# Start-up of a two-layer recurrent kernel: load order and queues, split second-layer weight load, later seeding of layer 1, and first-step tile order

A Trainium2 kernel in raw Bass, reviewed for correctness before it was run.

## The reference

~~~python
import numpy as np
import jax
import jax.numpy as jnp
def _softmax(x, axis=-1):
    return jax.nn.softmax(x, axis=axis)
def _gelu(x):
    return jax.nn.gelu(x, approximate=True)
def _silu(x):
    return jax.nn.silu(x)
def _sigmoid(x):
    return jax.nn.sigmoid(x)
def _layernorm(x, axis=-1, eps=1e-05):
    m = jnp.mean(x, axis=axis, keepdims=True)
    v = jnp.var(x, axis=axis, keepdims=True)
    return (x - m) / jnp.sqrt(v + eps)
def _scatter_add(tgt, idx, src, axis=0):
    return tgt.at[idx].add(src)
def _segment_sum(src, seg, n):
    return jax.ops.segment_sum(src, seg, n)
kernel_name = 'mk_cond_resid_d2_seqx_r2_10ffca'
def setup_inputs(seed: int=0):
    np.random.seed(seed)
    _w = jnp.asarray
    def _rec_inputs():
        import jax
        import jax.numpy as jnp
        _rk = jax.random.key(seed)
        x = -7.109e-05 + 0.9999 * jax.random.normal(jax.random.fold_in(_rk, 1), (8, 1024, 512), jnp.float32)
        _lenS = 1024 - jax.random.randint(jax.random.fold_in(_rk, 7), (8,), 0, max(1, 1024 // 4) + 1, jnp.int32)
        _lenS2 = 1024 - jax.random.randint(jax.random.fold_in(_rk, 8), (8,), 0, max(1, 1024 // 4) + 1, jnp.int32)
        cond_1024 = -0.00356592 + 0.997978 * jax.random.normal(jax.random.fold_in(_rk, 11), (8, 512), jnp.float32)
        return (x, cond_1024)
    x, cond_1024 = _rec_inputs()
    def _L0_cond_setup():
        import jax, jax.numpy as jnp
        import numpy as np
        import math
        N, T, D, H = (128, 256, 512, 512)
        key = jax.random.key(seed)
        k1, k2, k3, k4 = jax.random.split(key, 4)
        x = jax.random.normal(k1, (N, T, D), dtype=jnp.float32)
        h0 = jax.random.normal(k2, (N, H), dtype=jnp.float32)
        Wx = jax.random.normal(k3, (D, H), dtype=jnp.float32) / math.sqrt(D)
        Wh = jax.random.normal(k4, (H, H), dtype=jnp.float32) / math.sqrt(H)
        b = jnp.zeros((H,), dtype=jnp.float32)
        return {'x': x, 'h0': h0, 'Wx': Wx, 'Wh': Wh, 'b': b}
    _L0_cond_all = _L0_cond_setup()
    _L0_cond_in = {k: v for k, v in _L0_cond_all.items() if k in ('Wx', 'Wh', 'b')}
    del _L0_cond_all
    def _L1_cond_setup():
        import jax, jax.numpy as jnp
        import numpy as np
        N, T, D, H = (128, 256, 512, 512)
        key = jax.random.key(seed)
        k1, k2, k3, k4 = jax.random.split(key, 4)
        x = jax.random.normal(k1, (N, T, D), dtype=jnp.float32)
        h0 = jax.random.normal(k2, (N, H), dtype=jnp.float32)
        Wx = jax.random.normal(k3, (D, H), dtype=jnp.float32) / np.sqrt(D)
        Wh = jax.random.normal(k4, (H, H), dtype=jnp.float32) / np.sqrt(H)
        b = jnp.zeros((H,), dtype=jnp.float32)
        return {'x': x, 'h0': h0, 'Wx': Wx, 'Wh': Wh, 'b': b}
    _L1_cond_all = _L1_cond_setup()
    _L1_cond_in = {k: v for k, v in _L1_cond_all.items() if k in ('Wx', 'Wh', 'b')}
    del _L1_cond_all
    return {'x': x, 'cond_1024': cond_1024, 'L0_cond_Wx': _L0_cond_in['Wx'], 'L0_cond_Wh': _L0_cond_in['Wh'], 'L0_cond_b': _L0_cond_in['b'], 'L1_cond_Wx': _L1_cond_in['Wx'], 'L1_cond_Wh': _L1_cond_in['Wh'], 'L1_cond_b': _L1_cond_in['b']}
def reference(x, cond_1024, L0_cond_Wx, L0_cond_Wh, L0_cond_b, L1_cond_Wx, L1_cond_Wh, L1_cond_b):
    import jax
    import jax.numpy as jnp
    def _L0_cond_ref(x, h0, Wx, Wh, b):
        import jax, jax.numpy as jnp
        import numpy as np
        import math
        N, T, D, H = (128, 256, 512, 512)
        xW = jnp.einsum('ntd,dh->nth', x, Wx) + b
        def step(h_prev, xw_t):
            h_next = jnp.tanh(h_prev @ Wh + xw_t)
            return (h_next, h_next)
        _, hs = jax.lax.scan(step, h0, jnp.swapaxes(xW, 0, 1))
        return jnp.swapaxes(hs, 0, 1)
    def _L1_cond_ref(x, h0, Wx, Wh, b):
        import jax, jax.numpy as jnp
        import numpy as np
        N, T, D, H = (128, 256, 512, 512)
        xW = jnp.einsum('ntd,dh->tnh', x, Wx) + b
        def step(h, xw_t):
            h_next = jnp.tanh(h @ Wh + xw_t)
            return (h_next, h_next)
        _, hs = jax.lax.scan(step, h0, xW)
        return jnp.swapaxes(hs, 0, 1)
    x = x + _L0_cond_ref(x, cond_1024, L0_cond_Wx, L0_cond_Wh, L0_cond_b)
    x = x + _L1_cond_ref(x, cond_1024, L1_cond_Wx, L1_cond_Wh, L1_cond_b)
    return x
_drawn_inputs = setup_inputs
def setup_inputs(seed=0):
    import zlib
    import numpy as np
    out = dict(_drawn_inputs(seed))
    spreads = {'L0_cond_b': (0.0, 0.1), 'L1_cond_b': (0.0, 0.1)}
    factors = {}
    for name, (base, spread) in spreads.items():
        noise = np.random.default_rng([zlib.crc32(name.encode()), seed]).standard_normal(out[name].shape)
        drawn = base * np.exp(spread * noise) if base else spread * noise
        out[name] = jnp.asarray(drawn.astype(out[name].dtype))
    for name, factor in factors.items():
        out[name] = (out[name] * factor).astype(out[name].dtype)
    return out
~~~

## The kernel before

This version passed the check below.

~~~python
from contextlib import ExitStack
import numpy as np
import concourse.bass as bass
from concourse import mybir
F32 = mybir.dt.float32
BF16 = mybir.dt.bfloat16
ALU = mybir.AluOpType
ACT = mybir.ActivationFunctionType
AX = mybir.AxisListType
P = 128
B, T, D = 8, 1024, 512
KC = D // P
KB = (2, 2)
PARTS = 3
QG = 4
S4 = 4
ROWS = S4 * B
COLS = KC * B
GRP = S4 * COLS
NG = T // S4
BANK = 512
DMA = 16
RING = 8
HALF = 4 * (P + B)
LAG = RING - 1
WARM = (10, 3, 3)
IDLE = 3
PARTED = RING
FIRST = 1
AFTER = T // RING
LAYERS = (0, 1)
PIECES = (slice(0, KC - 1), slice(KC - 1, KC))
HALVES = (slice(0, KC // 2), slice(KC // 2, KC))
def number(l, s):
    n = s - LAG * l
    return n if 0 <= n < T else None
ORDER = [(l, n) for s in range(T + LAG) for l in LAYERS if (n := number(l, s)) is not None]
STEP_AT = {step: i + 1 for i, step in enumerate(ORDER)}
PROJECT = (((0, 3), (1, 0)), ((1, 1), (1, 2)), ((1, 3), (0, 0)), ((0, 1), (0, 2)))
BLOCKS = ((0, 1, 2), (1, 0, 2), (2, 1, 3), (3, 1, 2))
LOWEST = (0, 0, 1, 1)
def build(nc, x, h_init, weights, out):
    ctx = ExitStack()
    with ctx:
        def sb(name, shape, dt=F32):
            return ctx.enter_context(nc.sbuf_tensor(name, shape, dt))
        def psum(name):
            return ctx.enter_context(nc.psum_tensor(name, [P, BANK], F32))
        def sem(name):
            return ctx.enter_context(nc.semaphore(name))
        def upper(ap):
            return ap.bitcast(BF16).rearrange("p (n two) -> p n two", two=2)[:, :, 1]
        wx = [sb(f"wx{l}", [P, KC, D]) for l in LAYERS]
        wh = [sb(f"wh{l}", [P, KC, D]) for l in LAYERS]
        bias = [sb(f"bias{l}", [P, P]) for l in LAYERS]
        wh_rest = [sb(f"wh_rest{l}", [P, KB[l] * D]) for l in LAYERS]
        wh_part = [sb(f"wh_part{l}", [P, PARTS, KB[l] * D], BF16) for l in LAYERS]
        zeros = sb("zeros", [P, BANK], BF16)
        table = sb("table", [P, 1])
        ones = sb("ones", [P, P])
        mask = sb("mask", [P, P])
        h_first = sb("h_first", [P, COLS])
        h = [sb(f"h{l}", [P, 2 * HALF + B]) for l in LAYERS]
        z = [[sb(f"z{l}_{i}", [P, COLS]) for i in range(2)] for l in LAYERS]
        zt = [[sb(f"zt{l}_{i}", [P, P]) for i in range(2)] for l in LAYERS]
        x_pe, x_dve, x_mid, x_out = ([sb(f"{name}{j}", [P, GRP]) for j in range(2)]
                                     for name in ("x_pe", "x_dve", "x_mid", "x_out"))
        ps_xw = [[psum(f"ps_xw{l}_{i}") for i in range(2)] for l in LAYERS]
        ps_rec = [[psum(f"ps_rec{l}_{i}") for i in range(2)] for l in LAYERS]
        s_wx0 = [sem(f"wx0_loaded{i}") for i in range(2)]
        s_wx1 = sem("wx1_loaded")
        s_wh0 = [sem(f"wh0_loaded{i}") for i in range(2)]
        s_wh1 = sem("wh1_loaded")
        s_wrest = [sem(f"wh_rest{l}_made") for l in LAYERS]
        s_wpart = [sem(f"wh_part{l}_made") for l in LAYERS]
        s_bias = [sem(f"bias{l}_loaded") for l in LAYERS]
        s_zeros = sem("zeros_made")
        s_ones = sem("ones_made")
        s_mask = sem("mask_made")
        s_marked = sem("banks_marked")
        s_clear = sem("cleared")
        s_first = sem("h_first_loaded")
        s_hinit = sem("h_first_placed")
        s_hrest = sem("h_first_rest")
        x_first = [sem(f"x_first{j}") for j in range(2)]
        s_seed = sem("first_banks_seeded")
        seed0_done = [sem(f"seed0_done{j}") for j in range(2)]
        proj_done = [sem(f"proj{l}_done") for l in LAYERS]
        begun = [sem(f"begun{l}") for l in LAYERS]
        rec_done = sem("rec_done")
        zt_done = [sem(f"zt{l}_done") for l in LAYERS]
        z_done = [sem(f"z{l}_done") for l in LAYERS]
        rest_done = [sem(f"rest{l}_done") for l in LAYERS]
        split_done = [[sem(f"split{l}_done{j}") for j in range(2)] for l in LAYERS]
        mid_done = sem("mid_done")
        out_done = sem("out_done")
        x_pe_loaded = [sem(f"x_pe_loaded{j}") for j in range(2)]
        x_dve_loaded = [sem(f"x_dve_loaded{j}") for j in range(2)]
        out_free = [sem(f"out_free{j}") for j in range(2)]
        h_done = [sem(f"h_done{j}") for j in range(2)]
        def counted(l, s):
            return LAG - LAG % S4 <= s < T + LAG if l else 0 <= s < T
        def h_count(l, n, piece=1):
            s = n + LAG * l
            steps = [(m, t) for t in range(s - s % S4, s + 1) for m in LAYERS if counted(m, t)]
            return h_done[s // S4 % 2], 2 * steps.index((l, s)) + piece + 1
        def is_whole(l, n):
            return n >= T - LAG if l else n < PARTED
        def is_split(l, n):
            return n < T - 1 and not is_whole(l, n + 1)
        def pieces(l, n):
            return HALVES if is_whole(l, n) else PIECES
        def zt_count(l, n, piece=1):
            if l:
                return n + 1 + (max(n - (T - LAG), 0) + piece if is_whole(l, n) else 0)
            return 2 * n + piece + 1 if is_whole(l, n) else n + 1 + PARTED
        def z_count(l, n, piece):
            return 2 * (n if l else n - PARTED) + piece + 1
        def split_count(l, n):
            s = n + LAG * l
            return split_done[l][s // S4 % 2], s % S4 + 1
        block = ctx.enter_context(nc.Block())
        def window(n):
            w = n % RING
            return w // 4 * HALF + w % 4 * P + (32 if w % 4 == 3 else 0), B * ((n + 1) % 4)
        def h_step(l, n):
            at, _ = window(n)
            return h[l][:, at:at + P].rearrange("p (k r) -> p k r", r=ROWS)
        def h_of(l, n):
            off = window(n)[1]
            return h_step(l, n)[:, :, off:off + B]
        def rows_of_h(l, n):
            at = window(n - 1)[1]
            return zt[l][n % 2][:, :].rearrange("p (k r) -> p k r", r=ROWS)[:, :, at:at + B]
        def h_bits(l, n):
            at, _ = window(n)
            return h[l][:, at:at + P].bitcast(BF16).rearrange("p (k r two) -> p k r two", r=ROWS, two=2)[:, :, :, 1]
        def h_cols(n, part):
            at = BLOCKS[(n + 1) % S4][part] * B
            return slice(at, at + B)
        def x_of(xs, n):
            return xs[n // S4 % 2][:, :].rearrange("p (k s b) -> p s k b", s=S4, b=B)[:, n % S4]
        def rest(eng, l, n, part):
            step, to, of, tiles = h_step(l, n), h_cols(n, part), h_cols(n, part - 1), slice(0, KB[l])
            return eng.tensor_tensor(step[:, tiles, to], step[:, tiles, of], h_bits(l, n)[:, tiles, of], ALU.subtract)
        @block.sync
        def _(sp):
            def load(xs, loaded, c):
                sp.dma_start(xs[c % 2][:, :], x[:, c, :]).then_inc(loaded[c % 2], DMA)
            tiles = HALVES[0]
            sp.dma_start(wx[0][:, tiles, :], weights[0][0][:, tiles, :]).then_inc(s_wx0[0], DMA)
            sp.dma_start(x_pe[0][:, :], x[:, 0, :]).then_inc(x_first[0], DMA)
            sp.dma_start(wh[0][:, tiles, :], weights[0][1][:, tiles, :]).then_inc(s_wh0[0], DMA)
            sp.dma_start(x_pe[1][:, :], x[:, 1, :]).then_inc(x_first[1], DMA)
            for c in range(2):
                load(x_dve, x_dve_loaded, c)
            sp.wait_ge(proj_done[0], 1)
            load(x_pe, x_pe_loaded, 2)
            for e in s_wh0:
                sp.wait_ge(e, DMA)
            sp.dma_start(wh[1][:, :, :], weights[1][1]).then_inc(s_wh1, DMA)
            sp.dma_start(wx[1][:, :, :], weights[1][0]).then_inc(s_wx1, DMA)
            for c in range(1, NG + 4):
                if 3 <= c + 1 < NG:
                    sp.wait_ge(proj_done[0], c)
                    load(x_pe, x_pe_loaded, c + 1)
                if c >= 4:
                    sp.wait_ge(out_done, S4 * (c - 3))
                    sp.dma_start(out[:, c - 4, :], x_out[c % 2][:, :]).then_inc(out_free[c % 2], DMA)
                if 2 <= c < NG:
                    sp.wait_ge(mid_done, c - 1)
                    load(x_dve, x_dve_loaded, c)
            for e in out_free:
                sp.wait_ge(e, NG // 2 * DMA)
        @block.tensor
        def _(pe):
            def rows(bank, g):
                return bank[32 * g:32 * g + 32, 0:P]
            def project(l, c, k):
                src = (x_mid if l else x_pe)[c % 2][:, k * ROWS:(k + 1) * ROWS]
                for g in range(QG):
                    mm = pe.matmul(rows(ps_xw[l][c % 2], g), src, wx[l][:, k, g * P:(g + 1) * P], start=False,
                                   stop=False, skip_group_check=True, tile_position=(0, 32 * g))
                if k == KC - 1:
                    mm.then_inc(proj_done[l], 1)
            def in_parts(l, n):
                return 0 if is_whole(l, n) else KB[l]
            def recur_whole(l, n):
                if l or n:
                    pe.wait_ge(*h_count(l, n - 1, 0))
                else:
                    pe.wait_ge(s_hinit, 2)
                    pe.wait_ge(begun[0], 1)
                for k in range(in_parts(l, n), KC):
                    if (l, n) == (0, 0):
                        pe.wait_ge(s_wh0[k // 2], DMA)
                    elif k == pieces(l, n - 1)[1].start:
                        pe.wait_ge(*h_count(l, n - 1))
                    for g in range(QG):
                        mm = pe.matmul(rows(ps_rec[l][n % 2], g), h_step(l, n - 1)[:, k, :],
                                       wh[l][:, k, g * P:(g + 1) * P], start=False,
                                       stop=k == KC - 1 and not in_parts(l, n), skip_group_check=True,
                                       tile_position=(0, 32 * g))
                if not in_parts(l, n):
                    mm.then_inc(rec_done, 1)
            def recur_parts(l, n):
                if not in_parts(l, n):
                    return
                pe.wait_ge(*split_count(l, n - 1))
                for k in range(KB[l]):
                    for i in range(PARTS):
                        for g in range(QG):
                            at = k * D + g * P
                            mm = pe.matmul(rows(ps_rec[l][n % 2], g), h_bits(l, n - 1)[:, k, :],
                                           wh_part[l][:, i, at:at + P], start=False,
                                           stop=k == KB[l] - 1 and i == PARTS - 1, skip_group_check=True,
                                           tile_position=(0, 32 * g))
                mm.then_inc(rec_done, 1)
            def projection(s, half):
                l, k = PROJECT[s % S4][half]
                c = (s - S4) // S4 if l else (s + 6) // S4
                if 0 <= c < NG or l == 0 and s < T:
                    if k == 0 and l == 0:
                        pe.wait_ge(seed0_done[c % 2], 1)
                    if k == 0 and (l, c) == (1, 0):
                        pe.wait_ge(s_wx1, DMA)
                    if k == 0 and l == 1 and c in (0, NG - 1):
                        pe.wait_ge(mid_done, c + 1)
                    project(l, c, k)
            def slot(s):
                if s < T:
                    recur_parts(0, s)
                if s == 0:
                    pe.wait_ge(x_first[1], DMA)
                    for k in range(KC - 1):
                        project(0, 1, k)
                projection(s, 0)
                if (n := number(1, s)) is not None:
                    if n == 0:
                        pe.wait_ge(s_wh1, DMA)
                        pe.wait_ge(s_wpart[1], PARTS * KB[1])
                    recur_whole(1, n)
                    recur_parts(1, n)
                    if T + LAG - S4 <= s < T + LAG - 1:
                        warm(ps_rec[0][0], IDLE)
                projection(s, 1)
                if s < T:
                    recur_whole(0, s + 1)
            def turn(r):
                for s in range(RING * r, RING * (r + 1)):
                    slot(s)
            def warm(bank, rounds):
                for i in range(rounds):
                    for g in range(QG):
                        pe.matmul(bank[32 * g:32 * g + 32, :], zeros[:, 0:ROWS], zeros[:, :], start=True, stop=False,
                                  skip_group_check=True, tile_position=(0, 32 * g))
            pe.wait_ge(s_zeros, 1)
            for bank in (*ps_xw[0], *ps_xw[1], *ps_rec[0], *ps_rec[1]):
                for g in range(QG):
                    mm = pe.matmul(rows(bank, g), zeros[:, 0:ROWS], zeros[:, 0:P], start=True, stop=False,
                                   skip_group_check=True, tile_position=(0, 32 * g))
            mm.then_inc(s_marked, 1)
            warm(ps_rec[1][1], WARM[0])
            pe.wait_ge(x_first[0], DMA)
            pe.wait_ge(s_seed, 1)
            for k in range(KC):
                pe.wait_ge(s_wx0[k // 2], DMA)
                project(0, 0, k)
                if k % 2:
                    warm(ps_rec[1][1], WARM[k // 2 + 1])
            recur_whole(0, 0)
            for r in range(FIRST):
                turn(r)
            pe.wait_ge(s_wpart[0], PARTS * KB[0])
            with pe.Fori(0, AFTER - FIRST, 1):
                turn(FIRST)
            turn(AFTER)
        @block.scalar
        def _(act):
            def seed(l, c):
                return act.activation(ps_xw[l][c % 2][:, 0:P], bias[l][:, :], ACT.Copy)
            def begin(l, n):
                c, t = n // S4, n % S4
                if t == 0:
                    act.wait_ge(proj_done[l], c + 1)
                act.activation(ps_rec[l][n % 2][:, 0:P], ps_xw[l][c % 2][:, 0:P], ACT.Copy,
                               scale=mask[:, 32 * t:32 * t + 1]).then_inc(begun[l], 1)
            def tanh(l, n):
                for i, tiles in enumerate(pieces(l, n)):
                    if is_whole(l, n):
                        act.wait_ge(zt_done[l], zt_count(l, n, i))
                        src = rows_of_h(l, n)
                    else:
                        act.wait_ge(z_done[l], z_count(l, n, i))
                        src = z[l][n % 2][:, :].rearrange("p (k b) -> p k b", k=KC)
                    act.activation(h_of(l, n)[:, tiles, :], src[:, tiles, :], ACT.Tanh).then_inc(h_count(l, n)[0], 1)
            def slot(s):
                last = [(l, s - 1 - LAG * l) for l in LAYERS if counted(l, s - 1)]
                for l in LAYERS:
                    if (n := number(l, s)) is not None:
                        tanh(l, n)
                    if l == 1 and s % S4 == 0 and s:
                        done, count = h_count(*last[-1])
                        act.sem_inc(done, -count)
                    if l == 0 and s % S4 == 1 and 2 <= (c := (s + 7) // S4) < NG:
                        act.wait_ge(x_pe_loaded[c % 2], DMA * (c // 2))
                    if (n := number(l, s + 2)) is not None and n >= 2:
                        begin(l, n)
                    elif l == 1 and s + 2 == LAG + 1:
                        begin(l, 0)
                        begin(l, 1)
                        act.wait_ge(begun[1], 2)
                    if l == 1 and s < LAG and counted(l, s):
                        act.wait_ge(*h_count(0, s))
                        act.sem_inc(h_done[s // S4 % 2], 2)
                    if l == 0 and s % S4 == 1 and 2 <= (c := (s + 7) // S4) < NG + 2:
                        act.wait_ge(begun[0], S4 * (c - 1))
                        seed(0, c).then_inc(seed0_done[c % 2], 1)
                    if l == 0 and s % S4 == 1 and 2 <= (c := (s + 3) // S4) < NG + 2:
                        act.sem_inc(seed0_done[c % 2], -1)
                    if l == 1 and s % S4 == 2 and 2 <= (c := s // S4) < NG:
                        act.wait_ge(begun[1], S4 * (c - 1))
                        seed(1, c)
            tiles = HALVES[1]
            act.dma_start(wx[0][:, tiles, :], weights[0][0][:, tiles, :]).then_inc(s_wx0[1], DMA)
            act.dma_start(bias[0][:, :], weights[0][2]).then_inc(s_bias[0], DMA)
            act.dma_start(wh[0][:, tiles, :], weights[0][1][:, tiles, :]).then_inc(s_wh0[1], DMA)
            act.dma_start(bias[1][:, :], weights[1][2]).then_inc(s_bias[1], DMA)
            act.wait_ge(s_zeros, 1)
            act.activation(table[:, :], zeros[:, 0:1], ACT.Tanh)
            act.wait_ge(s_marked, 1)
            for l in LAYERS:
                act.wait_ge(s_bias[l], DMA)
                for c in range(2):
                    seed(l, c).then_inc(s_seed, 1)
                if l == 0:
                    act.wait_ge(s_mask, 1)
                    begin(0, 0)
                    begin(0, 1)
            for s in range(T + LAG):
                slot(s)
        @block.gpsimd
        def _(pool):
            pool.memset(h[1][:, :], 0.0).then_inc(s_clear, 1)
            pool.dma_start(h_first[:, :], h_init).then_inc(s_first, DMA)
            for l in LAYERS:
                for k in range(KB[l]):
                    pool.wait_ge(s_wh0[0] if l == 0 else s_wh1, DMA)
                    at = slice(k * D, (k + 1) * D)
                    full, left = wh[l][:, k, :], wh_rest[l][:, at]
                    pool.tensor_tensor(left, full, upper(full), ALU.subtract).then_inc(s_wrest[l], 1)
                    pool.tensor_copy(wh_part[l][:, 0, at], upper(full)).then_inc(s_wpart[l], 1)
                    pool.wait_ge(s_wrest[l], k + 1)
                    pool.tensor_copy(wh_part[l][:, 1, at], upper(left)).then_inc(s_wpart[l], 1)
                    pool.tensor_tensor(wh_part[l][:, 2, at], left, upper(left), ALU.subtract).then_inc(s_wpart[l], 1)
            for l, n in ORDER:
                if is_split(l, n):
                    pool.wait_ge(rest_done[l], n + 1 if l else n + 2 - PARTED)
                    rest(pool, l, n, 2).then_inc(split_count(l, n)[0], S4 if (l, n) == (0, PARTED - 1) else 1)
        @block.vector
        def _(dve):
            def turn(l, n):
                dve.wait_ge(rec_done, STEP_AT[l, n])
                for tiles in HALVES if is_whole(l, n) else (slice(0, KC),):
                    at = slice(tiles.start * ROWS, tiles.stop * ROWS)
                    dve.transpose(zt[l][n % 2][:, at], ps_rec[l][n % 2][:, at]).then_inc(zt_done[l], 1)
            def total(l, n):
                if is_whole(l, n):
                    return
                at = LOWEST[n % S4] * B
                dve.wait_ge(zt_done[l], zt_count(l, n))
                for tiles in PIECES:
                    dve.tensor_reduce(z[l][n % 2][:, :].rearrange("p (k b) -> p k b", k=KC)[:, tiles, :],
                                      zt[l][n % 2][:, :].rearrange("p (k r) -> p k r", r=ROWS)[
                                          :, tiles, at:at + PARTS * B].rearrange("p k (i b) -> p k b i", b=B),
                                      AX.X, ALU.add).then_inc(z_done[l], 1)
            def rest_first(l, n):
                if is_split(l, n):
                    dve.wait_ge(*h_count(l, n, 0))
                    rest(dve, l, n, 1).then_inc(rest_done[l], 1)
            def lower(l, n):
                if (n + LAG * l) % S4 == 0 and is_split(l, n - 1):
                    done, count = split_count(l, n - 1)
                    dve.sem_inc(done, -count)
            def sum_mid(n):
                c, t = n // S4, n % S4
                if n >= 2 * S4:
                    dve.wait_ge(out_done, n - 2 * S4 + 1)
                dve.wait_ge(*h_count(0, n))
                add = dve.tensor_tensor(x_of(x_mid, n), x_of(x_dve, n), h_of(0, n), ALU.add)
                if t == S4 - 1:
                    add.then_inc(mid_done, 1)
            def sum_out(n):
                c, t = n // S4, n % S4
                if t == 0 and c >= 2:
                    dve.wait_ge(out_free[c % 2], DMA * (c // 2))
                dve.wait_ge(*h_count(1, n))
                dve.tensor_tensor(x_of(x_out, n), x_of(x_mid, n), h_of(1, n), ALU.add).then_inc(out_done, 1)
            def slot(s):
                n0, n1, before = number(0, s), number(1, s), number(1, s - 1)
                if n0 is not None:
                    turn(0, n0)
                    lower(0, n0)
                    total(0, n0)
                if s % S4 == 0 and (c := s // S4) < NG:
                    dve.wait_ge(x_dve_loaded[c % 2], DMA * (c // 2 + 1))
                if before is not None:
                    sum_out(before)
                if n0 is not None:
                    rest_first(0, n0)
                if n1 is not None:
                    turn(1, n1)
                    lower(1, n1)
                    total(1, n1)
                if n0 is not None:
                    sum_mid(n0)
                if n1 is not None:
                    rest_first(1, n1)
            dve.memset(zeros[:, :], 0.0).then_inc(s_zeros, 1)
            dve.memset(h[0][:, :], 0.0).then_inc(s_clear, 1)
            dve.memset(ones[:, :], 0.0).then_inc(s_ones, 1)
            dve.wait_ge(s_ones, 1)
            for t in range(S4):
                at = (ROWS + B) * t
                dve.memset(ones[:, at:at + B], 1.0).then_inc(s_ones, 1)
            dve.wait_ge(s_ones, 1 + S4)
            dve.transpose(mask[:, :], ones[:, :]).then_inc(s_mask, 1)
            dve.wait_ge(s_clear, 2)
            dve.wait_ge(s_first, DMA)
            for dst in (h_of(0, -1), h_of(1, -1)):
                dve.tensor_copy(dst, h_first[:, :].rearrange("p (k b) -> p k b", k=KC)).then_inc(s_hinit, 1)
            dve.wait_ge(s_hinit, 2)
            rest(dve, 1, -1, 1).then_inc(s_hrest, 1)
            dve.wait_ge(s_hrest, 1)
            rest(dve, 1, -1, 2).then_inc(*split_count(1, -1))
            for s in range(T + LAG + 1):
                slot(s)
def kernel(x, cond_1024, L0_cond_Wx, L0_cond_Wh, L0_cond_b, L1_cond_Wx, L1_cond_Wh, L1_cond_b):
    import concourse.bacc as bacc
    from concourse.bass_utils import run_bass_kernel_spmd
    packed = np.ascontiguousarray
    x, cond = np.asarray(x), np.asarray(cond_1024)
    arrays = {
        "x_t": packed(x.reshape(B, T // S4, S4, QG, KC, 32).transpose(3, 5, 1, 4, 2, 0).reshape(P, T // S4, GRP)),
        "cond_t": packed(cond.reshape(B, QG, KC, 32).transpose(1, 3, 2, 0).reshape(P, COLS)),
    }
    for l, (wx, wh, b) in enumerate(((L0_cond_Wx, L0_cond_Wh, L0_cond_b), (L1_cond_Wx, L1_cond_Wh, L1_cond_b))):
        for name, w in (("wx", wx), ("wh", wh)):
            arrays[f"{name}{l}_in"] = packed(
                np.asarray(w).reshape(QG, KC, 32, D).transpose(0, 2, 1, 3).reshape(P, KC, D))
        arrays[f"b{l}_in"] = packed(np.repeat(np.asarray(b).reshape(QG, P), 32, axis=0))
    nc = bacc.Bacc("TRN2", target_bir_lowering=False, num_devices=1)
    ap = {n: nc.dram_tensor(n, a.shape, mybir.dt.from_np(a.dtype), kind="ExternalInput").ap()
          for n, a in arrays.items()}
    out = nc.dram_tensor("out_t", (P, T // S4, GRP), F32, kind="ExternalOutput").ap()
    build(nc, ap["x_t"], ap["cond_t"], [(ap[f"wx{l}_in"], ap[f"wh{l}_in"], ap[f"b{l}_in"]) for l in (0, 1)], out)
    r = run_bass_kernel_spmd(nc, [arrays], core_ids=[0])
    got = np.asarray(r.results[0]["out_t"])
    return np.ascontiguousarray(
        got.reshape(QG, 32, T // S4, KC, S4, B).transpose(5, 2, 4, 0, 3, 1).reshape(B, T, D))
~~~

## The change

The change shortens the time before the first recurrent step. It spreads the opening loads over the SP and ACT queues in the order they are needed, and takes the initial state off the Pool queue. Layer 1's recurrent weight arrives in two halves, so Pool can begin its bf16 splitting earlier, and that splitting is reordered to match. Layer 1's bias seeding moves behind ACT's first two slots, the first recurrent step consumes weight tiles in the order 2, 3, 0, 1, and one warm-up burst on the tensor engine is dropped.

~~~diff
--- before.py
+++ after.py
@@ -22,9 +22,9 @@
 DMA = 16
 RING = 8
 HALF = 4 * (P + B)
 LAG = RING - 1
-WARM = (10, 3, 3)
+WARM = (10, 3)
 IDLE = 3
 PARTED = RING
 FIRST = 1
 AFTER = T // RING
@@ -69,9 +69,9 @@
         ps_rec = [[psum(f"ps_rec{l}_{i}") for i in range(2)] for l in LAYERS]
         s_wx0 = [sem(f"wx0_loaded{i}") for i in range(2)]
         s_wx1 = sem("wx1_loaded")
         s_wh0 = [sem(f"wh0_loaded{i}") for i in range(2)]
-        s_wh1 = sem("wh1_loaded")
+        s_wh1 = [sem(f"wh1_loaded{i}") for i in range(2)]
         s_wrest = [sem(f"wh_rest{l}_made") for l in LAYERS]
         s_wpart = [sem(f"wh_part{l}_made") for l in LAYERS]
         s_bias = [sem(f"bias{l}_loaded") for l in LAYERS]
         s_zeros = sem("zeros_made")
@@ -149,18 +149,19 @@
                 sp.dma_start(xs[c % 2][:, :], x[:, c, :]).then_inc(loaded[c % 2], DMA)
             tiles = HALVES[0]
             sp.dma_start(wx[0][:, tiles, :], weights[0][0][:, tiles, :]).then_inc(s_wx0[0], DMA)
             sp.dma_start(x_pe[0][:, :], x[:, 0, :]).then_inc(x_first[0], DMA)
+            sp.dma_start(bias[0][:, :], weights[0][2]).then_inc(s_bias[0], DMA)
             sp.dma_start(wh[0][:, tiles, :], weights[0][1][:, tiles, :]).then_inc(s_wh0[0], DMA)
             sp.dma_start(x_pe[1][:, :], x[:, 1, :]).then_inc(x_first[1], DMA)
-            for c in range(2):
-                load(x_dve, x_dve_loaded, c)
+            load(x_dve, x_dve_loaded, 0)
             sp.wait_ge(proj_done[0], 1)
             load(x_pe, x_pe_loaded, 2)
-            for e in s_wh0:
-                sp.wait_ge(e, DMA)
-            sp.dma_start(wh[1][:, :, :], weights[1][1]).then_inc(s_wh1, DMA)
+            sp.dma_start(wh[1][:, tiles, :], weights[1][1][:, tiles, :]).then_inc(s_wh1[0], DMA)
             sp.dma_start(wx[1][:, :, :], weights[1][0]).then_inc(s_wx1, DMA)
+            tiles = HALVES[1]
+            sp.dma_start(wh[1][:, tiles, :], weights[1][1][:, tiles, :]).then_inc(s_wh1[1], DMA)
+            load(x_dve, x_dve_loaded, 1)
             for c in range(1, NG + 4):
                 if 3 <= c + 1 < NG:
                     sp.wait_ge(proj_done[0], c)
                     load(x_pe, x_pe_loaded, c + 1)
@@ -190,17 +191,18 @@
                     pe.wait_ge(*h_count(l, n - 1, 0))
                 else:
                     pe.wait_ge(s_hinit, 2)
                     pe.wait_ge(begun[0], 1)
-                for k in range(in_parts(l, n), KC):
+                tiles = (2, 3, 0, 1) if (l, n) == (0, 0) else range(in_parts(l, n), KC)
+                for k in tiles:
                     if (l, n) == (0, 0):
                         pe.wait_ge(s_wh0[k // 2], DMA)
                     elif k == pieces(l, n - 1)[1].start:
                         pe.wait_ge(*h_count(l, n - 1))
                     for g in range(QG):
                         mm = pe.matmul(rows(ps_rec[l][n % 2], g), h_step(l, n - 1)[:, k, :],
                                        wh[l][:, k, g * P:(g + 1) * P], start=False,
-                                       stop=k == KC - 1 and not in_parts(l, n), skip_group_check=True,
+                                       stop=k == tiles[-1] and not in_parts(l, n), skip_group_check=True,
                                        tile_position=(0, 32 * g))
                 if not in_parts(l, n):
                     mm.then_inc(rec_done, 1)
             def recur_parts(l, n):
@@ -236,9 +238,9 @@
                         project(0, 1, k)
                 projection(s, 0)
                 if (n := number(1, s)) is not None:
                     if n == 0:
-                        pe.wait_ge(s_wh1, DMA)
+                        pe.wait_ge(s_wh1[1], DMA)
                         pe.wait_ge(s_wpart[1], PARTS * KB[1])
                     recur_whole(1, n)
                     recur_parts(1, n)
                     if T + LAG - S4 <= s < T + LAG - 1:
@@ -265,10 +267,9 @@
             pe.wait_ge(s_seed, 1)
             for k in range(KC):
                 pe.wait_ge(s_wx0[k // 2], DMA)
                 project(0, 0, k)
-                if k % 2:
-                    warm(ps_rec[1][1], WARM[k // 2 + 1])
+            warm(ps_rec[1][1], WARM[1])
             recur_whole(0, 0)
             for r in range(FIRST):
                 turn(r)
             pe.wait_ge(s_wpart[0], PARTS * KB[0])
@@ -322,38 +323,38 @@
                         act.wait_ge(begun[1], S4 * (c - 1))
                         seed(1, c)
             tiles = HALVES[1]
             act.dma_start(wx[0][:, tiles, :], weights[0][0][:, tiles, :]).then_inc(s_wx0[1], DMA)
-            act.dma_start(bias[0][:, :], weights[0][2]).then_inc(s_bias[0], DMA)
+            act.dma_start(h_first[:, :], h_init).then_inc(s_first, DMA)
             act.dma_start(wh[0][:, tiles, :], weights[0][1][:, tiles, :]).then_inc(s_wh0[1], DMA)
             act.dma_start(bias[1][:, :], weights[1][2]).then_inc(s_bias[1], DMA)
             act.wait_ge(s_zeros, 1)
             act.activation(table[:, :], zeros[:, 0:1], ACT.Tanh)
             act.wait_ge(s_marked, 1)
-            for l in LAYERS:
-                act.wait_ge(s_bias[l], DMA)
-                for c in range(2):
-                    seed(l, c).then_inc(s_seed, 1)
-                if l == 0:
-                    act.wait_ge(s_mask, 1)
-                    begin(0, 0)
-                    begin(0, 1)
+            act.wait_ge(s_bias[0], DMA)
+            for c in range(2):
+                seed(0, c).then_inc(s_seed, 1)
+            act.wait_ge(s_mask, 1)
+            begin(0, 0)
+            begin(0, 1)
             for s in range(T + LAG):
                 slot(s)
+                if s == 1:
+                    act.wait_ge(s_bias[1], DMA)
+                    for c in range(2):
+                        seed(1, c)
         @block.gpsimd
         def _(pool):
             pool.memset(h[1][:, :], 0.0).then_inc(s_clear, 1)
-            pool.dma_start(h_first[:, :], h_init).then_inc(s_first, DMA)
-            for l in LAYERS:
-                for k in range(KB[l]):
-                    pool.wait_ge(s_wh0[0] if l == 0 else s_wh1, DMA)
-                    at = slice(k * D, (k + 1) * D)
-                    full, left = wh[l][:, k, :], wh_rest[l][:, at]
-                    pool.tensor_tensor(left, full, upper(full), ALU.subtract).then_inc(s_wrest[l], 1)
-                    pool.tensor_copy(wh_part[l][:, 0, at], upper(full)).then_inc(s_wpart[l], 1)
-                    pool.wait_ge(s_wrest[l], k + 1)
-                    pool.tensor_copy(wh_part[l][:, 1, at], upper(left)).then_inc(s_wpart[l], 1)
-                    pool.tensor_tensor(wh_part[l][:, 2, at], left, upper(left), ALU.subtract).then_inc(s_wpart[l], 1)
+            for l, k in ((0, 0), (1, 0), (1, 1), (0, 1)):
+                pool.wait_ge(s_wh0[0] if l == 0 else s_wh1[0], DMA)
+                at = slice(k * D, (k + 1) * D)
+                full, left = wh[l][:, k, :], wh_rest[l][:, at]
+                pool.tensor_tensor(left, full, upper(full), ALU.subtract).then_inc(s_wrest[l], 1)
+                pool.tensor_copy(wh_part[l][:, 0, at], upper(full)).then_inc(s_wpart[l], 1)
+                pool.wait_ge(s_wrest[l], k + 1)
+                pool.tensor_copy(wh_part[l][:, 1, at], upper(left)).then_inc(s_wpart[l], 1)
+                pool.tensor_tensor(wh_part[l][:, 2, at], left, upper(left), ALU.subtract).then_inc(s_wpart[l], 1)
             for l, n in ORDER:
                 if is_split(l, n):
                     pool.wait_ge(rest_done[l], n + 1 if l else n + 2 - PARTED)
                     rest(pool, l, n, 2).then_inc(split_count(l, n)[0], S4 if (l, n) == (0, PARTED - 1) else 1)
~~~

## The check

The check is the build for the chip, then a run in the instruction-level simulator with its race detector on. The run must end, and the outputs must be finite and agree with the reference within bounds. The ways it can end:

A. it passes
B. a data race: two accesses to the same memory (SBUF, PSUM or DRAM) that nothing orders, a PSUM bank conflict among them
C. a semaphore race: a wait that different increments can meet, or an increment or clear that is not ordered with a wait and can change what the wait sees
D. deadlock or hang: instructions wait on each other for ever, whether the build finds the cycle, the simulator stops, or the run times out
E. NaN or inf turns up in an output or on the way
F. wrong values: finite, but they differ from the reference by more than the check allows
G. a read of memory that was never written or still holds another tile's data, or an access out of bounds
H. the build refuses the kernel: no space, an operand or instruction that the hardware rules do not allow, or a check of the builder such as low-precision accumulation
I. the chip stops the program with an error

## The review, before the run

**Layer 1 seeds (least trusted).** `seed(1, c)` now runs after `slot(1)` on ACT and increments nothing. `s_seed` therefore ends at 2, not 4, and its only wait is `pe.wait_ge(s_seed, 1)`.
- The first PE write to `ps_xw[1][0]` after the marking pass is `project(1, 0, 0)`, in slot 4's second half. It waits on `mid_done` >= 1.
- That increment comes from `sum_mid(3)` on DVE, which waits on `h_count(0, 3)`, that is, on `tanh(0, 3)`. ACT issues this tanh in slot 3, after the seeds, and ACT is a strict FIFO.
- `project(1, 1, ·)` starts in slot 8, later still.
- The old code had no wait for `s_seed` >= 3 either, and the steady-state `seed(1, c)` also carries no increment. The form of ordering is the one that already passed.
- On the other side, `act.wait_ge(s_marked, 1)` orders the marking matmuls before the seeds. `s_bias[1]` is waited on before the read of `bias[1]`.
- ACT's own next reader, `begin(1, 0)` in slot 6, waits on `proj_done[1]`.

**Layer 0 seeds.** `project(0, 1, ·)` follows `recur_whole(0, 0)`, which waits on `begun[0]` >= 1. ACT makes that increment after both layer 0 seeds.

**Split `wh[1]`.** Pool reads tiles 0 and 1, which are exactly `HALVES[0]`, behind `s_wh1[0]`. At n = 0 PE reads tiles 2 and 3, behind `s_wh1[1]`.
- In the last seven steps layer 1 is whole, so PE also reads tiles 0 and 1 without waiting on `s_wh1[0]` itself. It has waited on `s_wpart[1]` >= 6, and Pool produces all six increments after its wait on `s_wh1[0]`. The order holds transitively.
- The two DMAs write disjoint bytes and have separate semaphores.

**Pool order (0,0), (1,0), (1,1), (0,1).** The waits `s_wrest[l]` >= k+1 see 1, 1, 2, 2, each on its own layer's counter. Each `s_wpart` still reaches 6. Slot 7 needs layer 1's count, and the point after turn 0 needs layer 0's. Pool depends on PE only through SP's wait for `proj_done[0]` >= 1, so no cycle forms.

**SP queue.** The dropped waits on `s_wh0` protected no buffer, because `wh[1]` and `wx[1]` are fresh.
- `x_dve[1]` is loaded later but still before its reload at c = 3. That reload waits on `mid_done` >= 2, after DVE has waited for 16 on `x_dve_loaded[1]`.
- `bias[0]` is issued ahead of every SP wait, so ACT cannot be stuck on it.
- `x_pe[0]` is reloaded only after `proj_done[0]` >= 1, as before.

**Initial state.** `h_first` moves to the ACT queue. DVE still waits for `s_first` at 16, and there is one DMA on that semaphore.

**First step order.** The waits are `s_wh0[1]`, `s_wh0[1]`, `s_wh0[0]`, `s_wh0[0]`, matching tiles 2, 3, 0, 1. `stop` falls on `tiles[-1]` = 1. For every other step `tiles` is a range ending at 3, as before. The increment to `rec_done` rides on the last matmul. `s_hinit` >= 2 covers all four state tiles. Only the fp32 summation order of one step changes.

**Warm-up.** `WARM` has two entries and only indices 0 and 1 are used. The remaining burst writes `ps_rec[1][1]`, a bank of its own. ACT first writes that bank in slot 6, after `proj_done[1]`. Written bits stay set, so the later `start=False` matmuls accumulate onto `begin`'s data.

**Build.** Every use of `s_wh1` is now indexed. The extra semaphore brings the total to roughly fifty. The sliced DMA shapes already occur for layer 0.

Nothing changes in the loop counts or in the rotating `h_done` and `split_done` counters.

A 93%, B 2%, C 1.5%, D 1%, E 0.3%, F 0.7%, G 0.5%, H 0.8%, I 0.2%.

Forecast: A

## The result

The version passed the check. It also gave the right result on a Trainium2 chip.

## An earlier try

An earlier version of this change failed with a data race:

~~~text
PsumBankConflict: PSUM bank conflict (core 0): DVE READ(ps_rec0_0) and the earlier PE WRITE(ps_rec0_0) both use PSUM bank 4, partitions 0-31, and nothing orders them: the earlier instruction is PE instruction #133 and engine DVE is only synchronized with PE instructions through #128. Two engines may not access one 2048-byte PSUM bank within the same 32-partition quadrant at the same time, reads included and whether or not their bytes overlap (here partitions 0-31 on PE and 0-127 on DVE): the bank is one single-ported RAM per partition and the hardware does not arbitrate. On trn2 the NEFF runs to completion and NRT reports TRAINIUM_NC_ERROR_TYPE_PSUM_COLLISION (NRT_EXEC_COMPLETED_WITH_ERR, code 1004), a colliding read can return corrupted data and a colliding Activation or DVE write is mostly dropped; measured for every pairing of a PE write, an Activation read or write and a DVE read or write in one block, clean across quadrants and across banks. Order the two with a semaphore wait, or put them on different banks. (neuron-cc's scheduler fences such pairs, in a pass concourse does not run; Tile serializes the accesses to each PSUM bank.)
[cut]
~~~

From that version to this one:

~~~diff
--- before.py
+++ after.py
@@ -23,7 +23,7 @@
 RING = 8
 HALF = 4 * (P + B)
 LAG = RING - 1
-WARM = (10, 3, 3)
+WARM = (10, 3)
 IDLE = 3
 PARTED = RING
 FIRST = 1
@@ -70,7 +70,7 @@
         s_wx0 = [sem(f"wx0_loaded{i}") for i in range(2)]
         s_wx1 = sem("wx1_loaded")
         s_wh0 = [sem(f"wh0_loaded{i}") for i in range(2)]
-        s_wh1 = sem("wh1_loaded")
+        s_wh1 = [sem(f"wh1_loaded{i}") for i in range(2)]
         s_wrest = [sem(f"wh_rest{l}_made") for l in LAYERS]
         s_wpart = [sem(f"wh_part{l}_made") for l in LAYERS]
         s_bias = [sem(f"bias{l}_loaded") for l in LAYERS]
@@ -88,7 +88,6 @@
         proj_done = [sem(f"proj{l}_done") for l in LAYERS]
         begun = [sem(f"begun{l}") for l in LAYERS]
         rec_done = sem("rec_done")
-        half_done = sem("half_done")
         zt_done = [sem(f"zt{l}_done") for l in LAYERS]
         z_done = [sem(f"z{l}_done") for l in LAYERS]
         rest_done = [sem(f"rest{l}_done") for l in LAYERS]
@@ -151,16 +150,17 @@
             tiles = HALVES[0]
             sp.dma_start(wx[0][:, tiles, :], weights[0][0][:, tiles, :]).then_inc(s_wx0[0], DMA)
             sp.dma_start(x_pe[0][:, :], x[:, 0, :]).then_inc(x_first[0], DMA)
+            sp.dma_start(bias[0][:, :], weights[0][2]).then_inc(s_bias[0], DMA)
             sp.dma_start(wh[0][:, tiles, :], weights[0][1][:, tiles, :]).then_inc(s_wh0[0], DMA)
             sp.dma_start(x_pe[1][:, :], x[:, 1, :]).then_inc(x_first[1], DMA)
-            for c in range(2):
-                load(x_dve, x_dve_loaded, c)
+            load(x_dve, x_dve_loaded, 0)
             sp.wait_ge(proj_done[0], 1)
             load(x_pe, x_pe_loaded, 2)
-            for e in s_wh0:
-                sp.wait_ge(e, DMA)
-            sp.dma_start(wh[1][:, :, :], weights[1][1]).then_inc(s_wh1, DMA)
+            sp.dma_start(wh[1][:, tiles, :], weights[1][1][:, tiles, :]).then_inc(s_wh1[0], DMA)
             sp.dma_start(wx[1][:, :, :], weights[1][0]).then_inc(s_wx1, DMA)
+            tiles = HALVES[1]
+            sp.dma_start(wh[1][:, tiles, :], weights[1][1][:, tiles, :]).then_inc(s_wh1[1], DMA)
+            load(x_dve, x_dve_loaded, 1)
             for c in range(1, NG + 4):
                 if 3 <= c + 1 < NG:
                     sp.wait_ge(proj_done[0], c)
@@ -192,31 +192,19 @@
                 else:
                     pe.wait_ge(s_hinit, 2)
                     pe.wait_ge(begun[0], 1)
-                split = HALVES[1].start if is_whole(l, n) else KC
-                for k in range(in_parts(l, n), split):
+                tiles = (2, 3, 0, 1) if (l, n) == (0, 0) else range(in_parts(l, n), KC)
+                for k in tiles:
                     if (l, n) == (0, 0):
                         pe.wait_ge(s_wh0[k // 2], DMA)
                     elif k == pieces(l, n - 1)[1].start:
                         pe.wait_ge(*h_count(l, n - 1))
                     for g in range(QG):
-                        pe.matmul(rows(ps_rec[l][n % 2], g), h_step(l, n - 1)[:, k, :],
-                                  wh[l][:, k, g * P:(g + 1) * P], start=False, stop=False, skip_group_check=True,
-                                  tile_position=(0, 32 * g))
-                if is_whole(l, n):
-                    second_half(l, n)
-            def second_half(l, n):
-                for i, tiles in enumerate(HALVES):
-                    at = slice(tiles.start * ROWS, tiles.stop * ROWS)
-                    for k in range(HALVES[1].start, KC):
-                        if i == 0 and (l, n) == (0, 0):
-                            pe.wait_ge(s_wh0[k // 2], DMA)
-                        elif i == 0 and k == pieces(l, n - 1)[1].start:
-                            pe.wait_ge(*h_count(l, n - 1))
-                        for g in range(QG):
-                            mm = pe.matmul(rows(ps_rec[l][n % 2], g)[:, at], h_step(l, n - 1)[:, k, :],
-                                           wh[l][:, k, g * P + at.start:g * P + at.stop], start=False,
-                                           stop=k == KC - 1, skip_group_check=True, tile_position=(0, 32 * g))
-                    mm.then_inc(rec_done if i else half_done, 1)
+                        mm = pe.matmul(rows(ps_rec[l][n % 2], g), h_step(l, n - 1)[:, k, :],
+                                       wh[l][:, k, g * P:(g + 1) * P], start=False,
+                                       stop=k == tiles[-1] and not in_parts(l, n), skip_group_check=True,
+                                       tile_position=(0, 32 * g))
+                if not in_parts(l, n):
+                    mm.then_inc(rec_done, 1)
             def recur_parts(l, n):
                 if not in_parts(l, n):
                     return
@@ -251,7 +239,7 @@
                 projection(s, 0)
                 if (n := number(1, s)) is not None:
                     if n == 0:
-                        pe.wait_ge(s_wh1, DMA)
+                        pe.wait_ge(s_wh1[1], DMA)
                         pe.wait_ge(s_wpart[1], PARTS * KB[1])
                     recur_whole(1, n)
                     recur_parts(1, n)
@@ -280,8 +268,7 @@
             for k in range(KC):
                 pe.wait_ge(s_wx0[k // 2], DMA)
                 project(0, 0, k)
-                if k % 2:
-                    warm(ps_rec[1][1], WARM[k // 2 + 1])
+            warm(ps_rec[1][1], WARM[1])
             recur_whole(0, 0)
             for r in range(FIRST):
                 turn(r)
@@ -337,36 +324,36 @@
                         seed(1, c)
             tiles = HALVES[1]
             act.dma_start(wx[0][:, tiles, :], weights[0][0][:, tiles, :]).then_inc(s_wx0[1], DMA)
-            act.dma_start(bias[0][:, :], weights[0][2]).then_inc(s_bias[0], DMA)
+            act.dma_start(h_first[:, :], h_init).then_inc(s_first, DMA)
             act.dma_start(wh[0][:, tiles, :], weights[0][1][:, tiles, :]).then_inc(s_wh0[1], DMA)
             act.dma_start(bias[1][:, :], weights[1][2]).then_inc(s_bias[1], DMA)
             act.wait_ge(s_zeros, 1)
             act.activation(table[:, :], zeros[:, 0:1], ACT.Tanh)
             act.wait_ge(s_marked, 1)
-            for l in LAYERS:
-                act.wait_ge(s_bias[l], DMA)
-                for c in range(2):
-                    seed(l, c).then_inc(s_seed, 1)
-                if l == 0:
-                    act.wait_ge(s_mask, 1)
-                    begin(0, 0)
-                    begin(0, 1)
+            act.wait_ge(s_bias[0], DMA)
+            for c in range(2):
+                seed(0, c).then_inc(s_seed, 1)
+            act.wait_ge(s_mask, 1)
+            begin(0, 0)
+            begin(0, 1)
             for s in range(T + LAG):
                 slot(s)
+                if s == 1:
+                    act.wait_ge(s_bias[1], DMA)
+                    for c in range(2):
+                        seed(1, c)
         @block.gpsimd
         def _(pool):
             pool.memset(h[1][:, :], 0.0).then_inc(s_clear, 1)
-            pool.dma_start(h_first[:, :], h_init).then_inc(s_first, DMA)
-            for l in LAYERS:
-                for k in range(KB[l]):
-                    pool.wait_ge(s_wh0[0] if l == 0 else s_wh1, DMA)
-                    at = slice(k * D, (k + 1) * D)
-                    full, left = wh[l][:, k, :], wh_rest[l][:, at]
-                    pool.tensor_tensor(left, full, upper(full), ALU.subtract).then_inc(s_wrest[l], 1)
-                    pool.tensor_copy(wh_part[l][:, 0, at], upper(full)).then_inc(s_wpart[l], 1)
-                    pool.wait_ge(s_wrest[l], k + 1)
-                    pool.tensor_copy(wh_part[l][:, 1, at], upper(left)).then_inc(s_wpart[l], 1)
-                    pool.tensor_tensor(wh_part[l][:, 2, at], left, upper(left), ALU.subtract).then_inc(s_wpart[l], 1)
+            for l, k in ((0, 0), (1, 0), (1, 1), (0, 1)):
+                pool.wait_ge(s_wh0[0] if l == 0 else s_wh1[0], DMA)
+                at = slice(k * D, (k + 1) * D)
+                full, left = wh[l][:, k, :], wh_rest[l][:, at]
+                pool.tensor_tensor(left, full, upper(full), ALU.subtract).then_inc(s_wrest[l], 1)
+                pool.tensor_copy(wh_part[l][:, 0, at], upper(full)).then_inc(s_wpart[l], 1)
+                pool.wait_ge(s_wrest[l], k + 1)
+                pool.tensor_copy(wh_part[l][:, 1, at], upper(left)).then_inc(s_wpart[l], 1)
+                pool.tensor_tensor(wh_part[l][:, 2, at], left, upper(left), ALU.subtract).then_inc(s_wpart[l], 1)
             for l, n in ORDER:
                 if is_split(l, n):
                     pool.wait_ge(rest_done[l], n + 1 if l else n + 2 - PARTED)
@@ -374,11 +361,8 @@
         @block.vector
         def _(dve):
             def turn(l, n):
-                for i, tiles in enumerate(HALVES if is_whole(l, n) else (slice(0, KC),)):
-                    if is_whole(l, n) and i == 0:
-                        dve.wait_ge(half_done, n + 1 if l == 0 else PARTED + n + 1 - (T - LAG))
-                    else:
-                        dve.wait_ge(rec_done, STEP_AT[l, n])
+                dve.wait_ge(rec_done, STEP_AT[l, n])
+                for tiles in HALVES if is_whole(l, n) else (slice(0, KC),):
                     at = slice(tiles.start * ROWS, tiles.stop * ROWS)
                     dve.transpose(zt[l][n % 2][:, at], ps_rec[l][n % 2][:, at]).then_inc(zt_done[l], 1)
             def total(l, n):
~~~

## Which parts matter

Each of these was run through the same check:

- the change without its part at lines 269 to 326 (from `if k % 2:`) of the kernel before: was refused by the build ("IndexError: tuple index out of range /   line 458, in kernel: build(nc, ap["x_t"], ap["cond_t"], [(ap[f"wx{l}_in"], ap[f"wh{l}_in"], ap[f"b{l}_in"]) for l in (0, 1)], out) /   line 176, in build: @block.tensor")

## Why

**Layer 1 seeds.** This is the riskiest move, because `seed(1, c)` now runs after ACT's `slot(1)` and signals nothing.
- The order comes from what ACT does afterwards. `tanh(0, 3)` sits at the head of ACT's slot 3, behind the seeds in a first-in first-out engine, and it raises `h_done[0]` to 8.
- DVE's `sum_mid(3)` waits for that count through `dve.wait_ge(*h_count(0, n))`, then performs `add.then_inc(mid_done, 1)`.
- PE reaches `project(1, 0, 0)` in the second half of slot 4, behind `pe.wait_ge(mid_done, c + 1)` with c = 0. `project(1, 1, 0)` is in slot 8, later in PE's order.
- Had the guard read `s == 3`, the seeds would follow `tanh(0, 3)`, and this chain would no longer order ACT's write before PE's in `ps_xw[1]` (not run).

**End of a step.** The earlier try decides what matters here. It raised `half_done` after the first 64 columns of `ps_rec` and let DVE transpose those while PE wrote the other columns of the same bank.
- Counting PE's matmuls from one, there are 32 marking, 40 warming, 16 projecting, 24 warming, 8 for tiles 0 and 1, and 8 for the first column half. That makes 128, the number the message gives as DVE's last synchronised point.
- Instructions 129 to 136 are the second column half, and 133 is its tile 3 on quadrant 0. The columns were disjoint, but the bank and quadrant were the same.
- Now `dve.wait_ge(rec_done, STEP_AT[l, n])` stands before both transposes. In `recur_whole`, `mm.then_inc(rec_done, 1)` comes after the loop over all tiles, so it rides on tile 1 in the order (2, 3, 0, 1).
- Tying that increment to `k == KC - 1` would have released DVE with tiles 0 and 1 still to come, the same kind of conflict (not run).

**Tile order against loads.** `pe.wait_ge(s_wh0[k // 2], DMA)` follows k, so the permuted order still waits for the right half of `wh[0]`.

**Split `wh[1]`.** Each half has its own semaphore.
- Pool reads tiles 0 and 1 behind `s_wh1[0]`. PE's first layer 1 step reads tiles 2 and 3 behind `pe.wait_ge(s_wh1[1], DMA)`.
- PE's later reads of tiles 0 and 1 are covered by `pe.wait_ge(s_wpart[1], PARTS * KB[1])`, since Pool raises that count only after its own wait.
- Waiting on `s_wh1[0]` in PE would not itself have ordered tiles 2 and 3 (not run).

**Pool order.** In (0,0), (1,0), (1,1), (0,1), each layer's k still rises from 0 to 1, so `pool.wait_ge(s_wrest[l], k + 1)` stays matched. Pool's wait for `wh[1]` depends on `proj_done[0]`, which PE raises without needing Pool's split weights, so no cycle forms.

**Warm-up.** `WARM` and its use had to change together. The run without the part at lines 269 to 326 kept `WARM[k // 2 + 1]`, which at k = 3 asks for index 2 of a two-entry tuple, and the build stopped with "IndexError: tuple index out of range".

**Not settled.** That run failed at build time, so it says nothing about the order of the moved seeds. No run isolates the seeds, the split load or the tile order. No timing is shown, so whether start-up became shorter is open.

## On a chip

The version also gave the right result on a Trainium2 chip, so correctness there is not left to the simulator alone. How many runs were made, and whether start-up is faster on the chip, nothing shown says. The earlier try's layout would have been a risk there: its message and the Trainium skill's page "PSUM — Partial Sum Buffer" both say that the hardware does not arbitrate two engines in one bank and quadrant, and that reads can return corrupted data.

## The review in hindsight

The forecast was right. The deciding step was on the seeds: the review saw that `s_seed` "ends at 2, not 4" and that the seeds signal nothing. It then followed the chain from ACT's `tanh(0, 3)` through `sum_mid(3)` and `mid_done` to `project(1, 0, 0)`. It also placed the first layer 1 reads of `wh[1]` on the second half, and covered the late reads of tiles 0 and 1 through `s_wpart[1]`.

One small gap is real. On the permuted first step it noted that `rec_done` "rides on the last matmul" but did not say why that matters. DVE's transposes share the bank with those matmuls, so an increment before the last tile would be a bank conflict. The earlier try failed on a bank conflict of this kind.

The review also did not say how thin the seed placement is. The chain holds with the seeds after slot 1 and would hold after slot 2. It would be lost after slot 3, where `tanh(0, 3)` already lies behind.

## What to carry to other kernels

When compute work is moved later and carries no semaphore of its own, find the first access on another engine and name a later signal on a compute instruction of the same engine that this access waits for. When a consumer is released part-way through an accumulation, compare bank and quadrant, not columns: the earlier try had disjoint columns and still conflicted. When a load is split, give each part its own semaphore and check which part each reader touches; the Trainium skill's page "DMA: Bandwidth & Descriptors" reports stale reads when two DMAs in flight shared one. When a table of constants is shortened, check every index into it in the same edit.
